# A change to a kernel

A Trainium2 kernel in raw Bass. Each change is traced through the code before it is run; then its result is given, and at the end why.

## The inputs

The reference program's inputs, by name, type and shape:

~~~text
L0_attn_hidden_states: float32 [2, 4096, 256]
L0_attn_W_in: float32 [256, 1288]
L0_attn_conv_w: float32 [768, 4]
L0_attn_conv_b: float32 [768]
L0_attn_dt_bias: float32 [8]
L0_attn_A_log: float32 [8]
L0_attn_D: float32 [8]
L0_attn_rms_w: float32 [512]
L0_attn_W_out: float32 [512, 256]
L0_attn_ln_g: float32 [256]
L0_attn_ln_b: float32 [256]
L0_ffn_weight: float32 [256, 256]
L0_ffn_aux_weight1: float32 [256, 256]
L0_ffn_aux_weight2: float32 [256, 256]
L0_ffn_bias: float32 [256]
~~~

## The kernel

This version passes the check below. Parts that the changes do not touch are left out, as marked.

~~~python
from contextlib import ExitStack
import numpy as np
import concourse.bass as bass
from concourse import mybir
F32 = mybir.dt.float32
F32R = mybir.dt.float32r
ALU = mybir.AluOpType
ACT = mybir.ActivationFunctionType
AXIS = mybir.AxisListType
P = 128
D = 256
DI = 512
H = 8
HD = DI // H
NS = 128
CONV = DI + 2 * NS
TAPS = 4
KD = D // P
KI = DI // P
CT = CONV // P
NG = CT // 2
Q = 2
HALO = TAPS - 1
PH = HALO + P
EPS = 1e-5
BIG = -1e30
BUF = 3
FB = D + H
ZC, CC, FC = 0, DI, DI + CONV
WC = FC + FB
GH = 4
GROUPS = Q * H // GH
LO = 32
LOG_TERMS = 6
SOFT_STEPS = LOG_TERMS + 5
def log1p_coefficients():
    w = (1 - np.cos(np.pi * (np.arange(64) + 0.5) / 64)) / 18
    s = np.sqrt(w)
    fit = np.polynomial.Chebyshev.fit(w, 2 * np.arctanh(s) / s, LOG_TERMS - 1, domain=[0, 1 / 9])
    return [float(c) for c in fit.convert(kind=np.polynomial.Polynomial).coef]
def program(nc, x, w_in, conv_w, conv_b, dt_bias, a_log, d_skip, rms_w, w_out, ln_g, ln_b,
            f1t, f2t, f3, f_bias, out):
    steps = x.shape[1] // P
# ... lines 44 to 46 left out
    with ExitStack() as ctx:
        def sb(name, shape, dt=F32):
            return ctx.enter_context(nc.sbuf_tensor(name, shape, dt))
        def sem(name):
            return ctx.enter_context(nc.semaphore(name))
        def sems(name, n):
            return [sem(f"{name}{i}") for i in range(n)]
        ring0, ring1, e_bank0, e_bank1, xt_bank, bg_bank, yoff_bank, yd_bank = [
            ctx.enter_context(nc.psum_tensor(n, [P, 512], F32))
            for n in ("ring0", "ring1", "e_bank0", "e_bank1", "xt_bank", "bg_bank", "yoff_bank", "yd_bank")]
        e_bank = [e_bank0, e_bank1]
        nw = KD * (DI + CONV + H)
        lay1 = sb("lay1", [P, 2 * Q * H * P])
        lay2 = sb("lay2", [P, 4 * Q * DI])
        win = lay1[:, 0:nw].rearrange("p (k n) -> p k n", k=KD)
        wh = sb("wh", [P, KD, WC], F32R)
        wl = sb("wl", [P, KD, WC], F32R)
        nf = KD * D
        nsel = 2 * H * P
        f1s = lay1[:, nw:nw + nf].rearrange("p (k n) -> p k n", k=KD)
        f2s = lay1[:, nw + nf:nw + 2 * nf].rearrange("p (k n) -> p k n", k=KD)
        sel = lay2[:, 0:nsel].rearrange("p (j t) -> p j t", t=P)
        mask = lay2[:, nsel:nsel + 4 * P].rearrange("p (j t) -> p j t", t=P)
        f3s = lay2[:, nsel + 4 * P:nsel + 4 * P + nf].rearrange("p (k n) -> p k n", k=KD)
        f23 = lay2[:, nsel + 4 * P + nf:nsel + 4 * P + 2 * nf].rearrange("p (k n) -> p k n", k=KD)
        at_g = nsel + 4 * P + 2 * nf
        sel_g = lay2[:, at_g:at_g + GROUPS * P].rearrange("p (g t) -> p g t", t=P)
        brow = sb("brow", [P, FB])
        bias_r = sb("bias_r", [P, FB], F32R)
        ones_r = sb("ones_r", [P, P], F32R)
        wo = sb("wo", [P, KI, D])
        rmsw = sb("rmsw", [P, KI])
        cw = sb("cw", [P, CT, TAPS])
        cb = sb("cb", [P, CT])
        a_neg = sb("a_neg", [P, Q * H])
        d_bc = sb("d_bc", [P, H])
        d_diag = sb("d_diag", [P, KI, P])
        lng = sb("lng", [P, D])
        lnb = sb("lnb", [P, D])
        ident = sb("ident", [P, P])
        ident_r = sb("ident_r", [P, P], F32R)
        ones = sb("ones", [P, P])
        upto = sb("upto", [P, P])
        after = sb("after", [P, P])
        mask_r = sb("mask_r", [P, 4 * P], F32R)
        sel_r = sb("sel_r", [P, GROUPS, P], F32R)
        own = sb("own", [P, GH])
        nhalf = sb("nhalf", [P, 2])
        xin = sb("xin", [P, BUF, Q, D])
        xn = sb("xn", [P, BUF, Q, D])
        xs = sb("xs", [P, BUF, CT, Q, P])
        gate = sb("gate", [P, BUF, Q, DI])
        res = sb("res", [P, BUF, Q, D])
        dts = sb("dts", [P, BUF, Q * H])
# ... lines 101 to 111 left out
        den = sb("den", [P, Q * H])
        rc = sb("rc", [P, Q * H])
        relu = sb("relu", [P, Q, H])
        sv = sb("sv", [P, Q * H])
        ww = sb("ww", [P, Q * H])
        pa = sb("pa", [P, Q * H])
        pb = sb("pb", [P, Q * H])
        a_wide = sb("a_wide", [P, P])
        w16 = sb("w16", [P, Q * H])
        ncs = sb("ncs", [P, Q * H])
        rows = sb("rows", [LO + Q * H, P], F32R)
        spread = sb("spread", [P, GH, P], F32R)
        xsb = sb("xsb", [P, Q, DI])
        xdt = sb("xdt", [P, Q, DI])
        xw = sb("xw", [P, Q, DI])
        btg = sb("btg", [P, Q, 2 * P])
        el, mm = (lay1[:, i * Q * H * P:(i + 1) * Q * H * P].rearrange("p (q h t) -> p q h t", q=Q, h=H)
                  for i in range(2))
        state = sb("state", [P, Q, DI])
        sdec = sb("sdec", [P, Q, DI])
        t1, yg = (lay2[:, i * Q * DI:(i + 1) * Q * DI].rearrange("p (q n) -> p q n", q=Q) for i in range(2))
        junk = sb("junk", [P, Q, DI])
        ss = sb("ss", [P, Q])
        sse = sb("sse", [P, Q])
        rr = sb("rr", [P, Q])
        yts = sb("yts", [P, Q, KI, P])
        hh = sb("hh", [P, Q, D])
# ... lines 139 to 143 left out
        s_gp = sem("s_gp")
# ... lines 145 to 159 left out
        c_in_psum, u_done = (sems(n, CT) for n in ("c_in_psum", "u_done"))
        th_done, xs_done = (sems(n, NG) for n in ("th_done", "xs_done"))
        tap_done = sems("tap_done", CT)
        halo_done, relu_done, ee_done = map(sem, ("halo_done", "relu_done", "ee_done"))
        soft = sem("soft")
        a_done, res_chain, res_done = map(sem, ("a_done", "res_chain", "res_done"))
        sums_in_psum, sums_read, rows_done, spread_done, w16_done, total_done = map(
            sem, ("sums_in_psum", "sums_read", "rows_done", "spread_done", "w16_done", "total_done"))
        (xt2_in_psum, xsb_done, xdt_done, xw_done, sdec_done, bg_in_psum, bg_read, yoff_in_psum, t1_done,
         st_in_psum, state_done, yd_in_psum, y_done, yg_done, ss_done, sse_done, rr_done, yt_in_psum, yts_done,
         o_in_psum, h_done, st2_done, mv2_done, ve2_done, rs2_done, hn_done, hg_done, out_done) = (
            sems(n, Q) for n in (
                "xt2_in_psum", "xsb_done", "xdt_done", "xw_done", "sdec_done", "bg_in_psum", "bg_read",
                "yoff_in_psum", "t1_done", "st_in_psum", "state_done", "yd_in_psum", "y_done", "yg_done",
                "ss_done", "sse_done", "rr_done", "yt_in_psum", "yts_done", "o_in_psum", "h_done", "st2_done",
                "mv2_done", "ve2_done", "rs2_done", "hn_done", "hg_done", "out_done"))
        e_in_psum, e_done, m_done = ([sems(f"{n}{q}_", 2) for q in range(Q)] for n in ("e_in_psum", "e_done", "m_done"))
        def begun(step):
            return not isinstance(step, int) or step >= 0
        def apart(eng):
            eng.sem_inc(s_apart, 1)
        def live(step):
            return not isinstance(step, int) or 0 <= step < steps
        def before(k, q):
            return (k, 0) if q else (k - 1, 1)
        first, last = BUF, (steps - 2) // BUF * BUF
        def passes(eng, one_pass):
            for k in range(-2, first):
                one_pass(k, k % BUF)
            with eng.Fori(first // BUF, last // BUF) as i:
                for b in range(BUF):
                    one_pass(i * BUF + b, b)
            for k in range(last, steps + 2):
                one_pass(k, k % BUF)
        def conv_bank(ct):
            return (ring0, ring0, ring1, ring1, ring0, ring1)[ct][:, 0:Q * PH].rearrange("p (q t) -> p q t", q=Q)
        def heads(ap):
            return ap.rearrange("p (h c) -> p h c", h=H)
        def per_head(ap):
            return ap.unsqueeze(2).to_broadcast([P, H, HD])
        def count16(k, b):
            if isinstance(k, int):
                return 16 * (k // BUF + 1)
            return (k - b) // BUF * 16 + 16
        block = ctx.enter_context(nc.Block())
        @block.sync
        def _(sp):
            for b in range(BUF):
                sp.sem_inc(stored[b], 16)
            def load(step, b, rows_at):
                sp.dma_start(xin[:, b], x_t[rows_at, :, :]).then_inc(x_loaded[b], 16)
# ... lines 211 to 223 left out
            for dst, src in loads:
                sp.dma_start(dst, src).then_inc(s_load, 16)
            sp.wait_ge(s_gp, 1)
            for row in (0, LO):
                sp.dma_start(brow[row:row + 1, 0:D], f_bias.rearrange("(a n) -> a n", a=1)).then_inc(s_load, 16)
                sp.dma_start(brow[row:row + 1, D:FB], dt_bias.rearrange("(a n) -> a n", a=1)).then_inc(s_load, 16)
            def rows_of(step):
                return slice(step * P, (step + 1) * P) if isinstance(step, int) else bass.ds(step * P, P)
            def one_pass(k, b, loads_on=True):
                b1 = (b + 1) % BUF
                if live(k + 1) and loads_on and live(k + 1 + BUF):
                    sp.wait_ge(res_done, k + 2)
                    load(k + 1 + BUF, b1, rows_of(k + 1 + BUF))
                if live(k - 1):
                    sp.wait_ge(out_done[0], k)
                    sp.wait_ge(out_done[1], k)
                    bo = (b - 1) % BUF
                    sp.dma_start(out_t[rows_of(k - 1), :, :], obuf[:, bo]).then_inc(stored[bo], 16)
# ... lines 242 to 249 left out
            for b in range(BUF):
                sp.wait_ge(stored[b], 16 + 16 * len(range(b, steps, BUF)))
        n_loads = 13 + 4
        @block.gpsimd
        def _(pool):
            g = nc.gpsimd
            g.memset(brow[:, :], 0.0).then_inc(s_gp, 1)
            g.memset(ident[:, :], 0.0).then_inc(s_gp, 1)
            g.memset(ones[:, :], 1.0).then_inc(s_gp, 1)
            g.memset(mask[:, :, :], 0.0).then_inc(s_gp, 1)
            g.memset(sel[:, :, :], 0.0).then_inc(s_gp, 1)
            g.memset(nhalf[:, :], -0.5).then_inc(s_gp, 1)
            g.memset(a_wide[:, :], 0.0).then_inc(s_gp, 1)
            g.memset(state[:, :, :], 0.0).then_inc(s_gp, 1)
            g.memset(xhl[:, 0, :, :, :, 0:HALO].bitcast(F32), 0.0).then_inc(halo_done, 1)
            pool.wait_ge(s_gp, 8)
            g.affine_select(out=ident[:, :], in_=ident[:, :], compare_op=ALU.not_equal, fill=1.0, base=0,
                            pattern=[[-1, P]], channel_multiplier=1).then_inc(s_gp, 1)
            g.affine_select(out=upto[:, :], in_=ones[:, :], compare_op=ALU.is_ge, fill=0.0, base=0,
                            pattern=[[1, P]], channel_multiplier=-1).then_inc(s_gp, 1)
            g.affine_select(out=after[:, :], in_=ones[:, :], compare_op=ALU.is_gt, fill=0.0, base=0,
                            pattern=[[-1, P]], channel_multiplier=1).then_inc(s_gp, 1)
            g.affine_select(out=mask[:, :, :], in_=mask[:, :, :], compare_op=ALU.is_ge, fill=BIG, base=0,
                            pattern=[[0, 4], [1, P]], channel_multiplier=-1).then_inc(s_gp, 1)
            g.affine_select(out=sel[:, :, :], in_=sel[:, :, :], compare_op=ALU.not_equal, fill=1.0, base=0,
                            pattern=[[-1, Q * H], [0, P]], channel_multiplier=1).then_inc(s_gp, 1)
            pool.wait_ge(s_gp, 13)
            g.affine_select(out=sel[:, :, :], in_=sel[:, :, :], compare_op=ALU.not_equal, fill=1.0, base=-LO,
                            pattern=[[-1, Q * H], [0, P]], channel_multiplier=1).then_inc(s_const, 1)
            pool.wait_ge(s_load, 16 * n_loads)
            pool.wait_ge(s_split, 1)
            def layer_norm_scale(k):
                pool.wait_ge(mv1_done, k + 1)
                apart(pool)
                g.tensor_scalar(ve1[:, :], mv1[:, :, 1], EPS, 1.0, ALU.add, ALU.mult).then_inc(ve1_done, 1)
                pool.wait_ge(ve1_done, k + 1)
                g.tensor_tensor(rs1[:, :], ve1[:, :], nhalf[:, :], ALU.pow).then_inc(rs1_done, 1)
            def halo(k, b):
                if not isinstance(k, int) or k > 0:
                    pool.wait_ge(xl_done, k)
                    apart(pool)
                    last_columns = xhl[:, (b - 1) % BUF].rearrange("p a k q t -> p (a k q) t")[:, :, P:PH]
                    g.tensor_copy(xhl[:, b].rearrange("p a k q t -> p (a k q) t")[:, :, 0:HALO], last_columns)\
                        .then_inc(halo_done, 1)
            def residual(k, b):
                pool.wait_ge(f_read[0], k + 1)
                pool.wait_ge(f_read[1], k + 1)
                if begun(k - BUF):
                    pool.wait_ge(out_done[0], k - BUF + 1)
                    pool.wait_ge(out_done[1], k - BUF + 1)
                g.tensor_tensor(res[:, b], xin[:, b], ft[:, :, :], ALU.add).then_inc(res_chain, 1)
            def residual_bias(k, b):
                pool.wait_ge(res_chain, k + 1)
                g.tensor_tensor(res[:, b], res[:, b], lnb[:, :].unsqueeze(1).to_broadcast([P, Q, D]), ALU.add)\
                    .then_inc(res_done, 1)
            def state_weights(k, b):
                pool.wait_ge(sums_read, k + 1)
                if begun(k - 1):
                    pool.wait_ge(xw_done[0], k)
                    pool.wait_ge(xw_done[1], k)
                g.tensor_tensor(w16[:, :], dts[:, b], exs[:, b, Q * H:2 * Q * H], ALU.mult).then_inc(w16_done, 1)
                g.tensor_tensor(exs[:, b, 2 * Q * H:3 * Q * H], exs[:, b, 0:Q * H], exs[:, b, Q * H:2 * Q * H], ALU.mult)\
                    .then_inc(total_done, 1)
            def spread_rows(k):
                pool.wait_ge(rows_done, k + 1)
                if begun(k - 1):
                    pool.wait_ge(e_in_psum[1][0], k)
                    pool.wait_ge(e_in_psum[1][1], k)
                n = LO + Q * H
                shape = [n, GH, P]
                g.tensor_tensor(spread[0:n], rows[:, :].bitcast(F32).unsqueeze(1).to_broadcast(shape),
                                own[0:n, :].unsqueeze(2).to_broadcast(shape), ALU.mult).then_inc(spread_done, 1)
            def scale_x(k, q):
                pool.wait_ge(xsb_done[q], k + 1)
                pool.wait_ge(w16_done, k + 1)
                g.tensor_tensor(heads(xw[:, q]), heads(xsb[:, q]), per_head(w16[:, q * H:(q + 1) * H]), ALU.mult)\
                    .then_inc(xw_done[q], 1)
            def x_times_dt(k, b, q):
                pool.wait_ge(xsb_done[q], k + 1)
                if begun(k - 1):
                    pool.wait_ge(yd_in_psum[q], k)
                g.tensor_tensor(heads(xdt[:, q]), heads(xsb[:, q]), per_head(dts[:, b, q * H:(q + 1) * H]), ALU.mult)\
                    .then_inc(xdt_done[q], 1)
            def decay_state(k, b, q):
                if begun(k - 1):
                    pool.wait_ge(state_done[q], k)
                pool.wait_ge(total_done, k + 1)
                g.tensor_tensor(heads(sdec[:, q]), heads(state[:, q]),
                                per_head(exs[:, b, 2 * Q * H + q * H:2 * Q * H + (q + 1) * H]), ALU.mult)\
                    .then_inc(sdec_done[q], 1)
            def rms_scale(k, q):
                pool.wait_ge(ss_done[q], k + 1)
                apart(pool)
                g.tensor_scalar(sse[:, q:q + 1], ss[:, q:q + 1], 1.0 / DI, EPS, ALU.mult, ALU.add).then_inc(sse_done[q], 1)
                pool.wait_ge(sse_done[q], k + 1)
                g.tensor_tensor(rr[:, q:q + 1], sse[:, q:q + 1], nhalf[:, 0:1], ALU.pow).then_inc(rr_done[q], 1)
            def last_norm_scale(k, q):
                pool.wait_ge(mv2_done[q], k + 1)
                apart(pool)
                g.tensor_scalar(ve2[:, q:q + 1], mv2[:, q, 1:2], EPS, 1.0, ALU.add, ALU.mult).then_inc(ve2_done[q], 1)
                pool.wait_ge(ve2_done[q], k + 1)
                g.tensor_tensor(rs2[:, q:q + 1], ve2[:, q:q + 1], nhalf[:, 0:1], ALU.pow).then_inc(rs2_done[q], 1)
            def output(k, b, q):
                pool.wait_ge(hn_done[q], k + 1)
                pool.wait_ge(stored[b], count16(k, b))
                g.tensor_tensor(obuf[:, b, q], hh[:, q], lng[:, :], ALU.mult).then_inc(hg_done[q], 1)
                pool.wait_ge(hg_done[q], k + 1)
                g.tensor_tensor(obuf[:, b, q], obuf[:, b, q], res[:, b, q], ALU.add).then_inc(out_done[q], 1)
            def one_pass(k, b):
# ... lines 359 to 370 left out
                if live(k - 1):
                    scale_x(k - 1, 1)
                if live(k + 1):
                    halo(k + 1, b1)
                if live(k - 1):
                    rms_scale(k - 1, 0)
                if live(k - 2):
                    output(k - 2, b1, 1)
                if live(k):
                    x_times_dt(k, b, 0)
                if live(k + 1):
                    residual(k + 1, b1)
                if live(k):
                    state_weights(k, b)
                    residual_bias(k, b)
                if live(k - 1):
                    rms_scale(k - 1, 1)
                if live(k):
                    decay_state(k, b, 0)
                    x_times_dt(k, b, 1)
                    scale_x(k, 0)
            passes(pool, one_pass)
        @block.vector
        def _(dve):
            v = nc.vector
            dve.wait_ge(s_load, 16 * n_loads)
            dve.wait_ge(s_an, 1)
            v.tensor_scalar(a_neg[:, :], a_neg[:, :], -1.0, None, ALU.mult).then_inc(s_split, 1)
            parts = [(win[:, :, 0:DI], ZC, DI, 1.0), (win[:, :, DI:DI + CONV], CC, CONV, 1.0),
                     (win[:, :, DI + CONV:DI + CONV + H], FC + D, H, 1.0)]
            for src, at, n, scale in (parts[0], parts[2]):
                v.tensor_scalar(wh[:, :, at:at + n], src, scale, None, ALU.mult).then_inc(s_high, 1)
            v.tensor_copy(bias_r[:, :], brow[:, :]).then_inc(s_high, 1)
            dve.wait_ge(s_const, 1)
            v.tensor_copy(ident_r[:, :], ident[:, :])
            v.tensor_copy(mask_r[:, :], mask[:, :, :].rearrange("p a t -> p (a t)"))
            v.tensor_reduce(sel_g[:, :, :], sel[:, :, :].rearrange("p (g j) t -> p g t j", j=GH), AXIS.X, ALU.add)
            v.tensor_reduce(own[:, :], sel[:, :, 0].rearrange("p (g j) -> p j g", j=GH), AXIS.X, ALU.add).then_inc(s_sel, 1)
            v.tensor_copy(ones_r[:, :], ones[:, :])
            v.tensor_copy(spread[:, :, :], a_wide[:, :].unsqueeze(1).to_broadcast([P, GH, P]))
            dve.wait_ge(s_high, 4)
            dve.wait_ge(s_sel, 1)
            v.tensor_copy(sel_r[:, :, :], sel_g[:, :, :])
            for src, at, n, scale in parts:
                for kd in range(KD):
                    v.scalar_tensor_tensor(out=wl[:, kd, at:at + n], in0=src[:, kd], scalar=scale,
                                           in1=wh[:, kd, at:at + n].bitcast(F32), op0=ALU.mult, op1=ALU.subtract)
            v.tensor_tensor(bias_r[LO:LO + 1, :], brow[LO:LO + 1, :], bias_r[LO:LO + 1, :].bitcast(F32), ALU.subtract)
            for ki in range(KI):
                for e in range(2):
                    part = slice(e * HD, (e + 1) * HD)
                    v.tensor_scalar(d_diag[part, ki], ident[part, :], d_bc[part, 2 * ki + e:2 * ki + e + 1], None, ALU.mult)
            for ki in range(KI):
                v.tensor_scalar(wo[:, ki], wo[:, ki], rmsw[:, ki:ki + 1], None, ALU.mult)
            for m, bank in enumerate((ring0, ring1)):
                dve.wait_ge(s_fhigh, m + 1)
                last = v.tensor_tensor(wl[:, m, FC:FC + D], bank[:, 0:D], wh[:, m, FC:FC + D].bitcast(F32), ALU.subtract)
            last.then_inc(s_split, 1)
            dve.wait_ge(s_split, 2)
            def norm_stats(k, b):
                dve.wait_ge(x_loaded[b], count16(k, b))
                for q in range(Q):
                    last = v.bn_stats(st1[:, q], xin[:, b, q])
                last.then_inc(st1_done, 1)
            def norm_mean_var(k):
                dve.wait_ge(st1_done, k + 1)
                apart(dve)
                for q in range(Q):
                    last = v.bn_aggr(mv1[:, q], st1[:, q])
                last.then_inc(mv1_done, 1)
            def norm_apply(k, b):
                if begun(k - BUF):
                    dve.wait_ge(h_done[1], k - BUF + 1)
                dve.wait_ge(rs1_done, k + 1)
                for q in range(Q):
                    last = v.tensor_scalar(xn[:, b, q], xin[:, b, q], mv1[:, q, 0:1], rs1[:, q:q + 1],
                                           ALU.subtract, ALU.mult)
                last.then_inc(xn_done, 1)
            def low_part(k, b):
                dve.wait_ge(xh_done, k + 1)
                high, low = (xhl[:, b, a, :, :, HALO:PH].rearrange("p k q t -> p (k q) t") for a in (0, 1))
                v.tensor_tensor(low, ring1[:, :].rearrange("p (j t) -> p j t", t=P), high.bitcast(F32), ALU.subtract)\
                    .then_inc(xl_done, 1)
            def tap(k, ct, t):
                if t == 0:
                    dve.wait_ge(u_done[ct], k + 1)
                else:
                    dve.wait_ge(tap_done[ct], HALO * k + t)
                v.scalar_tensor_tensor(out=u[:, ct], in0=conv_bank(ct)[:, :, t:t + P], scalar=cw[:, ct, t:t + 1],
                                       in1=u[:, ct], op0=ALU.mult, op1=ALU.add).then_inc(tap_done[ct], 1)
            def softplus(k, b, i):
                lead = logc[-1]
# ... lines 463 to 486 left out
                else:
                    twice = [P, 2, Q * H]
                    wide = a_wide[:, 0:2 * LO].rearrange("p (r n) -> p r n", r=2)[:, :, 0:Q * H]
                    v.tensor_tensor(wide, dts[:, b].unsqueeze(1).to_broadcast(twice),
                                    a_neg[:, :].unsqueeze(1).to_broadcast(twice), ALU.mult).then_inc(a_done, 1)
                    return
                ins.then_inc(soft, 1)
            def low_rows(k):
                dve.wait_ge(sums_read, k + 1)
                v.tensor_tensor(rows[LO:LO + Q * H, :], bg_bank[LO:LO + Q * H, 64:64 + P],
                                rows[LO:LO + Q * H, :].bitcast(F32), ALU.subtract).then_inc(rows_done, 1)
            def weigh(k, q, half):
                dve.wait_ge(e_done[q][half], k + 1)
                dve.wait_ge(bg_read[q], k + 1)
                hs = slice(4 * half, 4 * half + 4)
                v.tensor_tensor(mm[:, q, hs], el[:, q, hs], btg[:, q, P:2 * P].unsqueeze(1).to_broadcast([P, 4, P]),
                                ALU.mult).then_inc(m_done[q][half], 1)
            def scale_off(k, b, q):
                dve.wait_ge(yoff_in_psum[q], k + 1)
                v.tensor_tensor(heads(t1[:, q]), heads(yoff_bank[:, :]), per_head(exs[:, b, q * H:(q + 1) * H]), ALU.mult)\
                    .then_inc(t1_done[q], 1)
            def new_state(k, q):
                dve.wait_ge(st_in_psum[q], k + 1)
                dve.wait_ge(sdec_done[q], k + 1)
                v.tensor_tensor(state[:, q], xt_bank[:, :], sdec[:, q], ALU.add).then_inc(state_done[q], 1)
            def add_diag(k, q):
                dve.wait_ge(yd_in_psum[q], k + 1)
                dve.wait_ge(t1_done[q], k + 1)
                v.tensor_tensor(yd_bank[:, :], yd_bank[:, :], t1[:, q], ALU.add).then_inc(y_done[q], 1)
            def apply_gate(k, b, q):
                dve.wait_ge(y_done[q], k + 1)
                v.tensor_tensor(yg[:, q], yd_bank[:, :], gate[:, b, q], ALU.mult).then_inc(yg_done[q], 1)
            def last_h(k, b, q):
                if begun(k - 1):
                    dve.wait_ge(hg_done[q], k)
                dve.wait_ge(o_in_psum[q], k + 1)
                dve.wait_ge(rr_done[q], k + 1)
                v.scalar_tensor_tensor(out=hh[:, q], in0=yoff_bank[:, 0:D], scalar=rr[:, q:q + 1], in1=xn[:, b, q],
                                       op0=ALU.mult, op1=ALU.add).then_inc(h_done[q], 1)
            def last_stats(k, q):
                dve.wait_ge(h_done[q], k + 1)
                v.bn_stats(st2[:, q], hh[:, q]).then_inc(st2_done[q], 1)
            def last_mean_var(k, q):
                dve.wait_ge(st2_done[q], k + 1)
                apart(dve)
                v.bn_aggr(mv2[:, q], st2[:, q]).then_inc(mv2_done[q], 1)
            def last_apply(k, q):
                dve.wait_ge(rs2_done[q], k + 1)
                v.tensor_scalar(hh[:, q], hh[:, q], mv2[:, q, 0:1], rs2[:, q:q + 1], ALU.subtract, ALU.mult)\
                    .then_inc(hn_done[q], 1)
# ... lines 537 to 625 left out
        def _(act):
            s = nc.scalar
            act.wait_ge(s_load, 16 * n_loads)
            s.activation(a_neg[:, :], a_neg[:, :], ACT.Exp).then_inc(s_an, 1)
            s.activation(wh[:, :, CC:CC + CONV], win[:, :, DI:DI + CONV], ACT.Copy).then_inc(s_high, 1)
            for m, bank in enumerate((ring0, ring1)):
                act.wait_ge(s_f23, m + 1)
                s.activation(f23[:, m, :], bank[:, 0:D], ACT.Copy).then_inc(s_f23s, 1)
            for m, bank in enumerate((ring0, ring1)):
                act.wait_ge(s_f123, m + 1)
                s.activation(wh[:, m, FC:FC + D], bank[:, 0:D], ACT.Copy).then_inc(s_fhigh, 1)
            act.wait_ge(s_split, 2)
            def high_part(k, b):
                act.wait_ge(xt_in_psum, k + 1)
                s.activation(xhl[:, b, 0, :, :, HALO:PH].rearrange("p k q t -> p (k q) t"),
                             ring1[:, :].rearrange("p (j t) -> p j t", t=P), ACT.Copy).then_inc(xh_done, 1)
            def branch(k, q):
                act.wait_ge(f_in_psum[q], k + 1)
                bank = (ring0, ring1)[q]
                if begun(k - 1):
                    act.wait_ge(res_chain, k)
                    act.wait_ge(a_done, k)
                s.activation(ft[:, q], bank[:, 0:D], ACT.Tanh)
                s.activation(relu[:, q], bank[:, D:FB], ACT.Relu)
                s.activation(vabs[:, q], bank[:, D:FB], ACT.Abs).then_inc(f_read[q], 1)
            def conv_in(k, ct):
                act.wait_ge(c_in_psum[ct], k + 1)
                if begun(k - 1):
                    act.wait_ge(xs_done[ct // 2], k)
                s.activation(u[:, ct], conv_bank(ct)[:, :, HALO:PH], ACT.Identity, bias=cb[:, ct:ct + 1],
                             scale=cw[:, ct, HALO:TAPS]).then_inc(u_done[ct], 1)
            def softplus_exp(k):
                act.wait_ge(f_read[0], k + 1)
                act.wait_ge(f_read[1], k + 1)
                s.activation(ee[:, :], vabs[:, :, :].rearrange("p q h -> p (q h)"), ACT.Exp, scale=-1.0)\
                    .then_inc(ee_done, 1)
            def conv_silu(k, b, c):
                act.wait_ge(tap_done[2 * c], HALO * (k + 1))
                act.wait_ge(tap_done[2 * c + 1], HALO * (k + 1))
                part = slice(2 * c, 2 * c + 2)
                s.activation(xs[:, b, part], u[:, part], ACT.Silu).then_inc(xs_done[c], 1)
            def z_silu(k, b, q):
                act.wait_ge(z_in_psum[q], k + 1)
                bank = (ring1, ring0)[q]
                s.activation(gate[:, b, q], bank[:, :], ACT.Silu).then_inc(gate_done[q], 1)
            def sums(k, b):
                act.wait_ge(sums_in_psum, k + 1)
                if begun(k - 1):
                    act.wait_ge(e_done[1][0], k)
                    act.wait_ge(e_done[1][1], k)
                    act.wait_ge(spread_done, k)
                s.activation(exs[:, b, 0:2 * Q * H], bg_bank[:, 0:2 * Q * H], ACT.Exp)
                s.mul(ncs[:, :], bg_bank[:, 0:Q * H], -1.0)
                s.activation(rows[:, :], bg_bank[0:LO + Q * H, 64:64 + P], ACT.Copy).then_inc(sums_read, 1)
            def x_tokens(k, q):
                act.wait_ge(xt2_in_psum[q], k + 1)
                s.activation(xsb[:, q], xt_bank[:, :], ACT.Copy).then_inc(xsb_done[q], 1)
            def b_and_g(k, q):
                if begun(k - 1):
                    act.wait_ge(st_in_psum[q], k)
                act.wait_ge(bg_in_psum[q], k + 1)
                s.activation(btg[:, q], bg_bank[:, 0:2 * P], ACT.Copy).then_inc(bg_read[q], 1)
            def decay(k, q, half):
                act.wait_ge(e_in_psum[q][half], k + 1)
                if begun(k - 1):
                    act.wait_ge(m_done[q][half], k)
                act.wait_ge(sums_read, k + 1)
                for j in range(4):
                    h = 4 * half + j
                    last = s.activation(el[:, q, h], e_bank[half][:, j * P:(j + 1) * P], ACT.Exp,
                                        bias=ncs[:, q * H + h:q * H + h + 1])
                last.then_inc(e_done[q][half], 1)
            def square(k, q):
                act.wait_ge(yg_done[q], k + 1)
                s.activation(junk[:, q], yg[:, q], ACT.Square, accum_out=ss[:, q:q + 1]).then_inc(ss_done[q], 1)
            def y_channels(k, q):
                act.wait_ge(yt_in_psum[q], k + 1)
                s.activation(yts[:, q].rearrange("p k t -> p (k t)"), yd_bank[:, :], ACT.Copy).then_inc(yts_done[q], 1)
            def one_pass(k, b):
                b1, b2 = (b + 1) % BUF, (b + 2) % BUF
                if live(k + 1):
# ... lines 707 to 752 left out
        def _(pe):
            mul, tr = nc.tensor.matmul, nc.tensor.transpose
            pe.wait_ge(s_load, 16 * n_loads)
            for m, bank in enumerate((ring0, ring1)):
                for kd in range(KD):
                    last = mul(bank[:, 0:D], f2s[:, kd, m * P:(m + 1) * P], f3s[:, kd], start=kd == 0, stop=kd == KD - 1)
                last.then_inc(s_f23, 1)
            pe.wait_ge(s_f23s, KD)
            for m, bank in enumerate((ring0, ring1)):
                for kd in range(KD):
                    last = mul(bank[:, 0:D], f1s[:, kd, m * P:(m + 1) * P], f23[:, kd], start=kd == 0, stop=kd == KD - 1)
                last.then_inc(s_f123, 1)
            pe.wait_ge(s_split, 2)
            def transpose_x(k, b):
                pe.wait_ge(xn_done, k + 1)
                if begun(k - 1):
                    pe.wait_ge(tap_done[5], HALO * k)
                for kd in range(KD):
                    for q in range(Q):
                        at = (kd * Q + q) * P
                        last = tr(ring1[:, at:at + P], xn[:, b, q, kd * P:(kd + 1) * P], ident[:, :])
                last.then_inc(xt_in_psum, 1)
            def split_products(out, pairs, first=True):
                n = len(pairs)
                for i, (a, c) in enumerate(pairs):
                    last = mul(out, a, c, start=first and i == 0, stop=i == n - 1)
                return last
# ... lines 780 to 800 left out
            def z_project(k, b, q):
                if q == 0:
                    pe.wait_ge(tap_done[3], HALO * (k + 1))
                else:
                    pe.wait_ge(tap_done[4], HALO * (k + 1))
                cols = slice(ZC, ZC + DI)
                pairs = []
                for kd in range(KD):
                    xh, xl = (xhl[:, b, a, kd, q, HALO:PH] for a in (0, 1))
                    pairs += [(xh, wh[:, kd, cols]), (xh, wl[:, kd, cols]), (xl, wh[:, kd, cols])]
                split_products((ring1, ring0)[q][:, :], pairs).then_inc(z_in_psum[q], 1)
            def branch_project(k, b, q):
# ... lines 813 to 820 left out
                for kd in range(KD):
                    xh, xl = (xhl[:, b, a, kd, q, HALO:PH] for a in (0, 1))
                    pairs += [(xh, wh[:, kd, cols]), (xh, wl[:, kd, cols]), (xl, wh[:, kd, cols])]
                split_products(bank, pairs, first=False).then_inc(f_in_psum[q], 1)
            def sums(k):
                pe.wait_ge(a_done, k + 1)
                if begun(k - 1):
                    pe.wait_ge(bg_read[1], k)
                n = Q * H
                mul(bg_bank[:, 0:n], upto[:, :], a_wide[:, 0:n], start=True, stop=True)
                mul(bg_bank[:, n:2 * n], after[:, :], a_wide[:, 0:n], start=True, stop=True)
                mul(bg_bank[:, 64:64 + P], a_wide[:, :], upto[:, :], start=True, stop=True).then_inc(sums_in_psum, 1)
            def x_tokens(k, b, q):
                pe.wait_ge(xs_done[0], k + 1)
                pe.wait_ge(xs_done[1], k + 1)
                if begun(k - 1):
                    pe.wait_ge(state_done[q], k)
                elif q == 1:
                    pe.wait_ge(xsb_done[0], k + 1)
                for ct in range(KI):
                    last = tr(xt_bank[:, ct * P:(ct + 1) * P], xs[:, b, ct, q], ident[:, :])
                last.then_inc(xt2_in_psum[q], 1)
            def b_and_g(k, b, q):
                if q == 0:
                    pe.wait_ge(rows_done, k + 1)
                else:
                    pe.wait_ge(bg_read[0], k + 1)
                pe.wait_ge(xs_done[2], k + 1)
                tr(bg_bank[:, 0:P], xs[:, b, KI, q], ident[:, :])
                mul(bg_bank[:, P:2 * P], xs[:, b, KI, q], xs[:, b, KI + 1, q], start=True, stop=True)\
                    .then_inc(bg_in_psum[q], 1)
            def exponents(k, q, half):
                pe.wait_ge(spread_done, k + 1)
                if begun(k - 1 + q):
                    pe.wait_ge(e_done[1 - q][half], k + q)
                bank = e_bank[half]
                mul(bank[:, :], ident_r[:, :], mask_r[:, :], start=True, stop=False)
                mul(bank[:, :], sel_r[:, 2 * q + half], spread[:, :, :].rearrange("p j t -> p (j t)"), start=False, stop=True)\
                    .then_inc(e_in_psum[q][half], 1)
            def y_off(k, b, q):
                kp, qp = before(*before(k, q))
                if begun(kp):
                    pe.wait_ge(h_done[qp], kp + 1)
                if begun(k - 1):
                    pe.wait_ge(state_done[q], k)
                pe.wait_ge(xs_done[2], k + 1)
                mul(yoff_bank[:, :], xs[:, b, KI + 1, q], state[:, q], start=True, stop=True).then_inc(yoff_in_psum[q], 1)
            def states(k, q):
                kn, qn = (k, 1) if q == 0 else (k + 1, 0)
                if live(kn):
                    pe.wait_ge(xsb_done[qn], kn + 1)
                else:
                    pe.wait_ge(state_done[0], k + 1)
                pe.wait_ge(xw_done[q], k + 1)
                pe.wait_ge(bg_read[q], k + 1)
                mul(xt_bank[:, :], btg[:, q, 0:P], xw[:, q], start=True, stop=True).then_inc(st_in_psum[q], 1)
            def y_skip(k, b, q):
                if begun(k - 1 + q):
                    pe.wait_ge(yts_done[1 - q], k + q)
                pe.wait_ge(xs_done[0], k + 1)
                pe.wait_ge(xs_done[1], k + 1)
                for ct in range(KI):
                    mul(yd_bank[:, ct * P:(ct + 1) * P], xs[:, b, ct, q], d_diag[:, ct], start=ct == 0, stop=False)
            def y_diag(k, q):
                pe.wait_ge(xdt_done[q], k + 1)
                for h in range(H):
                    if h % 4 == 0:
                        pe.wait_ge(m_done[q][h // 4], k + 1)
                    last = mul(yd_bank[:, h * HD:(h + 1) * HD], mm[:, q, h], xdt[:, q, h * HD:(h + 1) * HD],
                               start=False, stop=h == H - 1)
                last.then_inc(yd_in_psum[q], 1)
            def transpose_y(k, q):
                pe.wait_ge(yg_done[q], k + 1)
                for ki in range(KI):
                    last = tr(yd_bank[:, ki * P:(ki + 1) * P], yg[:, q, ki * P:(ki + 1) * P], ident[:, :])
                last.then_inc(yt_in_psum[q], 1)
            def out_project(k, q):
                pe.wait_ge(yts_done[q], k + 1)
                kn, qn = (k, 1) if q == 0 else (k + 1, 0)
                if live(kn):
                    pe.wait_ge(t1_done[qn], kn + 1)
                else:
                    pe.wait_ge(h_done[1 - q], k + 1)
                for ki in range(KI):
                    last = mul(yoff_bank[:, 0:D], yts[:, q, ki], wo[:, ki], start=ki == 0, stop=ki == KI - 1)
                last.then_inc(o_in_psum[q], 1)
            def one_pass(k, b):
                b1, b2, bo = (b + 1) % BUF, (b + 2) % BUF, (b - 1) % BUF
# ... lines 909 to 961 left out
def kernel(**inputs):
# ... lines 963 to 986 left out
    for name, value in laid_out.items():
        value = _np.ascontiguousarray(value)
        arrays[f"in_{name}_dram"] = value
        args.append(nc.dram_tensor(f"in_{name}_dram", value.shape, _mybir.dt.from_np(value.dtype), kind="ExternalInput").ap())
    args.append(nc.dram_tensor("out_0_dram", laid_out["x"].shape, _mybir.dt.float32, kind="ExternalOutput").ap())
# ... lines 992 to 995 left out
~~~

## The check

Each version is built for the chip and then run in the instruction-level simulator with its race detector on. The run must end, and the outputs must be finite and agree with the reference within bounds. A version can fail by a data race, a semaphore race, a deadlock, NaN or inf, wrong values, a read of memory that it has not written, or a refusal by the build. The simulator fills memory that was never written with NaN and refuses most reads of bytes that still belong to an earlier tile.

## Change 1, to the kernel above

~~~diff
--- before.py
+++ after.py
@@ -31,6 +31,7 @@
 GH = 4
 GROUPS = Q * H // GH
 LO = 32
+HALF = P // 2
 LOG_TERMS = 6
 SOFT_STEPS = LOG_TERMS + 5
 def log1p_coefficients():
@@ -84,11 +85,10 @@
         lng = sb("lng", [P, D])
         lnb = sb("lnb", [P, D])
         ident = sb("ident", [P, P])
-        ident_r = sb("ident_r", [P, P], F32R)
         ones = sb("ones", [P, P])
         upto = sb("upto", [P, P])
         after = sb("after", [P, P])
-        mask_r = sb("mask_r", [P, 4 * P], F32R)
+        minus_r = sb("minus_r", [P, GROUPS, GH, P], F32R)
         sel_r = sb("sel_r", [P, GROUPS, P], F32R)
         own = sb("own", [P, GH])
         nhalf = sb("nhalf", [P, 2])
@@ -118,15 +118,13 @@
         pb = sb("pb", [P, Q * H])
         a_wide = sb("a_wide", [P, P])
         w16 = sb("w16", [P, Q * H])
-        ncs = sb("ncs", [P, Q * H])
-        rows = sb("rows", [LO + Q * H, P], F32R)
+        rows = sb("rows", [P, P], F32R)
         spread = sb("spread", [P, GH, P], F32R)
         xsb = sb("xsb", [P, Q, DI])
         xdt = sb("xdt", [P, Q, DI])
         xw = sb("xw", [P, Q, DI])
         btg = sb("btg", [P, Q, 2 * P])
-        el, mm = (lay1[:, i * Q * H * P:(i + 1) * Q * H * P].rearrange("p (q h t) -> p q h t", q=Q, h=H)
-                  for i in range(2))
+        mm = lay1[:, 0:Q * H * P].rearrange("p (q h t) -> p q h t", q=Q, h=H)
         state = sb("state", [P, Q, DI])
         sdec = sb("sdec", [P, Q, DI])
         t1, yg = (lay2[:, i * Q * DI:(i + 1) * Q * DI].rearrange("p (q n) -> p q n", q=Q) for i in range(2))
@@ -269,11 +267,15 @@
                             pattern=[[1, P]], channel_multiplier=-1).then_inc(s_gp, 1)
             g.affine_select(out=after[:, :], in_=ones[:, :], compare_op=ALU.is_gt, fill=0.0, base=0,
                             pattern=[[-1, P]], channel_multiplier=1).then_inc(s_gp, 1)
-            g.affine_select(out=mask[:, :, :], in_=mask[:, :, :], compare_op=ALU.is_ge, fill=BIG, base=0,
-                            pattern=[[0, 4], [1, P]], channel_multiplier=-1).then_inc(s_gp, 1)
+            g.affine_select(out=mask[:, 0], in_=mask[:, 0], compare_op=ALU.is_ge, fill=BIG, base=0,
+                            pattern=[[1, P]], channel_multiplier=-1).then_inc(s_gp, 1)
+            g.affine_select(out=mask[:, 1], in_=mask[:, 1], compare_op=ALU.is_ge, fill=BIG, base=HALF,
+                            pattern=[[1, P]], channel_multiplier=-1).then_inc(s_gp, 1)
+            g.affine_select(out=mask[:, 2], in_=mask[:, 2], compare_op=ALU.not_equal, fill=1.0, base=-HALF,
+                            pattern=[[-1, P]], channel_multiplier=1).then_inc(s_gp, 1)
             g.affine_select(out=sel[:, :, :], in_=sel[:, :, :], compare_op=ALU.not_equal, fill=1.0, base=0,
                             pattern=[[-1, Q * H], [0, P]], channel_multiplier=1).then_inc(s_gp, 1)
-            pool.wait_ge(s_gp, 13)
+            pool.wait_ge(s_gp, 15)
             g.affine_select(out=sel[:, :, :], in_=sel[:, :, :], compare_op=ALU.not_equal, fill=1.0, base=-LO,
                             pattern=[[-1, Q * H], [0, P]], channel_multiplier=1).then_inc(s_const, 1)
             pool.wait_ge(s_load, 16 * n_loads)
@@ -317,7 +319,7 @@
                     pool.wait_ge(e_in_psum[1][1], k)
                 n = LO + Q * H
                 shape = [n, GH, P]
-                g.tensor_tensor(spread[0:n], rows[:, :].bitcast(F32).unsqueeze(1).to_broadcast(shape),
+                g.tensor_tensor(spread[0:n], rows[0:n, :].bitcast(F32).unsqueeze(1).to_broadcast(shape),
                                 own[0:n, :].unsqueeze(2).to_broadcast(shape), ALU.mult).then_inc(spread_done, 1)
             def scale_x(k, q):
                 pool.wait_ge(xsb_done[q], k + 1)
@@ -402,15 +404,21 @@
                 v.tensor_scalar(wh[:, :, at:at + n], src, scale, None, ALU.mult).then_inc(s_high, 1)
             v.tensor_copy(bias_r[:, :], brow[:, :]).then_inc(s_high, 1)
             dve.wait_ge(s_const, 1)
-            v.tensor_copy(ident_r[:, :], ident[:, :])
-            v.tensor_copy(mask_r[:, :], mask[:, :, :].rearrange("p a t -> p (a t)"))
+            low, high = slice(0, HALF), slice(HALF, P)
+            v.tensor_scalar(minus_r[low, :, :, :], sel[low, :, :].rearrange("p (g j) t -> p g j t", j=GH), -1.0, None, ALU.mult)
+            v.tensor_copy(minus_r[high, :, :, :].rearrange("p g j t -> p (g j) t"),
+                          mask[high, 1].unsqueeze(1).to_broadcast([HALF, Q * H, P]))
+            v.tensor_copy(rows[low, :], a_wide[low, :])
+            v.tensor_copy(rows[high, :], mask[high, 2])
             v.tensor_reduce(sel_g[:, :, :], sel[:, :, :].rearrange("p (g j) t -> p g t j", j=GH), AXIS.X, ALU.add)
             v.tensor_reduce(own[:, :], sel[:, :, 0].rearrange("p (g j) -> p j g", j=GH), AXIS.X, ALU.add).then_inc(s_sel, 1)
             v.tensor_copy(ones_r[:, :], ones[:, :])
-            v.tensor_copy(spread[:, :, :], a_wide[:, :].unsqueeze(1).to_broadcast([P, GH, P]))
+            v.tensor_copy(spread[low, :, :], a_wide[low, :].unsqueeze(1).to_broadcast([HALF, GH, P]))
+            v.tensor_copy(spread[high, :, :], mask[high, 0].unsqueeze(1).to_broadcast([HALF, GH, P]))
             dve.wait_ge(s_high, 4)
             dve.wait_ge(s_sel, 1)
-            v.tensor_copy(sel_r[:, :, :], sel_g[:, :, :])
+            v.tensor_copy(sel_r[low, :, :], sel_g[low, :, :])
+            v.tensor_copy(sel_r[high, :, :], ident[high, :].unsqueeze(1).to_broadcast([HALF, GROUPS, P]))
             for src, at, n, scale in parts:
                 for kd in range(KD):
                     v.scalar_tensor_tensor(out=wl[:, kd, at:at + n], in0=src[:, kd], scalar=scale,
@@ -498,9 +506,11 @@
             def weigh(k, q, half):
                 dve.wait_ge(e_done[q][half], k + 1)
                 dve.wait_ge(bg_read[q], k + 1)
+                if begun(k - 1):
+                    dve.wait_ge(yd_in_psum[q], k)
                 hs = slice(4 * half, 4 * half + 4)
-                v.tensor_tensor(mm[:, q, hs], el[:, q, hs], btg[:, q, P:2 * P].unsqueeze(1).to_broadcast([P, 4, P]),
-                                ALU.mult).then_inc(m_done[q][half], 1)
+                v.tensor_tensor(mm[:, q, hs], e_bank[half][:, :].rearrange("p (j t) -> p j t", t=P),
+                                btg[:, q, P:2 * P].unsqueeze(1).to_broadcast([P, 4, P]), ALU.mult).then_inc(m_done[q][half], 1)
             def scale_off(k, b, q):
                 dve.wait_ge(yoff_in_psum[q], k + 1)
                 v.tensor_tensor(heads(t1[:, q]), heads(yoff_bank[:, :]), per_head(exs[:, b, q * H:(q + 1) * H]), ALU.mult)\
@@ -671,30 +681,24 @@
             def sums(k, b):
                 act.wait_ge(sums_in_psum, k + 1)
                 if begun(k - 1):
-                    act.wait_ge(e_done[1][0], k)
-                    act.wait_ge(e_done[1][1], k)
+                    act.wait_ge(e_in_psum[1][0], k)
+                    act.wait_ge(e_in_psum[1][1], k)
                     act.wait_ge(spread_done, k)
                 s.activation(exs[:, b, 0:2 * Q * H], bg_bank[:, 0:2 * Q * H], ACT.Exp)
-                s.mul(ncs[:, :], bg_bank[:, 0:Q * H], -1.0)
-                s.activation(rows[:, :], bg_bank[0:LO + Q * H, 64:64 + P], ACT.Copy).then_inc(sums_read, 1)
+                s.activation(rows[0:LO + Q * H, :], bg_bank[0:LO + Q * H, 64:64 + P], ACT.Copy).then_inc(sums_read, 1)
             def x_tokens(k, q):
                 act.wait_ge(xt2_in_psum[q], k + 1)
                 s.activation(xsb[:, q], xt_bank[:, :], ACT.Copy).then_inc(xsb_done[q], 1)
             def b_and_g(k, q):
                 if begun(k - 1):
                     act.wait_ge(st_in_psum[q], k)
+                    act.wait_ge(m_done[q][0], k)
+                    act.wait_ge(m_done[q][1], k)
                 act.wait_ge(bg_in_psum[q], k + 1)
                 s.activation(btg[:, q], bg_bank[:, 0:2 * P], ACT.Copy).then_inc(bg_read[q], 1)
             def decay(k, q, half):
                 act.wait_ge(e_in_psum[q][half], k + 1)
-                if begun(k - 1):
-                    act.wait_ge(m_done[q][half], k)
-                act.wait_ge(sums_read, k + 1)
-                for j in range(4):
-                    h = 4 * half + j
-                    last = s.activation(el[:, q, h], e_bank[half][:, j * P:(j + 1) * P], ACT.Exp,
-                                        bias=ncs[:, q * H + h:q * H + h + 1])
-                last.then_inc(e_done[q][half], 1)
+                s.activation(e_bank[half][:, :], e_bank[half][:, :], ACT.Exp).then_inc(e_done[q][half], 1)
             def square(k, q):
                 act.wait_ge(yg_done[q], k + 1)
                 s.activation(junk[:, q], yg[:, q], ACT.Square, accum_out=ss[:, q:q + 1]).then_inc(ss_done[q], 1)
@@ -852,9 +856,9 @@
             def exponents(k, q, half):
                 pe.wait_ge(spread_done, k + 1)
                 if begun(k - 1 + q):
-                    pe.wait_ge(e_done[1 - q][half], k + q)
+                    pe.wait_ge(m_done[1 - q][half], k + q)
                 bank = e_bank[half]
-                mul(bank[:, :], ident_r[:, :], mask_r[:, :], start=True, stop=False)
+                mul(bank[:, :], rows[:, :], minus_r[:, 2 * q + half].rearrange("p j t -> p (j t)"), start=True, stop=False)
                 mul(bank[:, :], sel_r[:, 2 * q + half], spread[:, :, :].rearrange("p j t -> p (j t)"), start=False, stop=True)\
                     .then_inc(e_in_psum[q][half], 1)
             def y_off(k, b, q):
~~~

### Trace

1. The diff, hunk by hunk.
- `HALF = P // 2` = 64.
- `ident_r`, `mask_r` go; `minus_r` [128, 4, 4, 128] F32R comes.
- `ncs`, `el` go; `rows` grows from 48 to 128 partitions; `mm` moves from `lay1[:, 2048:4096]` to `lay1[:, 0:2048]`.
- GpSimd: one mask select becomes three (`mask[:, 0..2]`); the `s_gp` wait goes 13 to 15.
- `spread_rows` reads `rows[0:n]`, n = 48.
- VectorE setup fills low and high halves of `minus_r`, `rows`, `spread`, `sel_r`.
- `weigh` reads `e_bank[half]` and gains `yd_in_psum[q] >= k`.
- ScalarE `sums` waits on `e_in_psum[1][*]` instead of `e_done[1][*]`, drops `ncs`, writes `rows[0:48]`.
- ScalarE `b_and_g` gains two `m_done[q]` waits.
- `decay` is one in-place Exp on the bank, with two waits removed.
- `exponents` waits on `m_done[1 - q][half]`; its first matmul is `rows` by `minus_r`.

2. `s_gp`: 8 memsets, then selects on ident, upto, after, three masks, sel: 8 + 7 = 15, equal to the wait. `wait_ge(s_gp, 8)` stands between `memset(mask)` and the selects, which write disjoint slices. `s_const` rises after the wait for 15, so `dve.wait_ge(s_const, 1)` covers mask, sel, ident and the zeroed `a_wide`.

3. Space per partition. Added: `minus_r` 4·4·128·4 = 8192 B. Removed: 512 + 2048 + 64 = 2624 B. `rows` stays 512 B. Net +5568 B; declarations are left out, so the total cannot be formed.

4. Masks, with the convention fixed by `upto` (keep where base + mult·p + pattern·t compares true, else fill).
- `mask[:, 0]`: 0 where t ≥ p, else BIG.
- `mask[:, 1]`: 64 − p + c ≥ 0, so 0 where c ≥ p − 64, else BIG.
- `mask[:, 2]`: p − 64 − c ≠ 0 keeps 0, so 1 at c = p − 64.

5. Values of the bank, out[s, (j, t)], h = 4g + j, g = 2q + half. A matmul gives lhsT.T @ rhs.
- First matmul, partitions 0..63: `sel[p, h, :]` is 1 at p = h and p = 32 + h, so `minus_r` picks −(rows[h, s] + rows[32 + h, s]). In the old code rows 0..15 and 32..47 were summed for cs[t] through `sel_g` and `own`; the same sum here gives −cs[s] at the same precision. That replaces `bias=ncs`.
- First matmul, partitions 64..127: rows[p, s] = 1 at s = p − 64, so for s < 64 it adds mask1[s + 64, t]: 0 if t ≥ s, else BIG. For s ≥ 64 it adds 0.
- Second matmul, low: sel_g[p, g] · rows[p, t] · own[p, j] = cs[t], as before. High: ident[p, s] gives mask0[s, t] for s ≥ 64, and 0 for s < 64.
- Sum: cs[t] − cs[s] + causal mask, one BIG at most per element. 0 · (−1e30) is finite, and exp(−1e30) = 0. The value equals the old `el`.

6. Is every partition of the matmul operands written first? `rows[0:64]` and `spread[0:64]` get zeros from `a_wide`, the high halves get masks. The loop rewrites only 0:48, so 48..63 stay 0 and 64..127 stay constant. `minus_r` and `sel_r` are filled in both halves. These writes precede `last.then_inc(s_split, 1)` on VectorE, and ScalarE and TensorE wait `s_split >= 2`. The setup read of `a_wide[low]` is on the engine that later writes it, ahead of `dve.wait_ge(s_split, 2)`. `sel_g[low]` is read after `s_sel`.

7. Legality. New setup operations have one SBUF input, start at partition 0 or 64, span 64 partitions and have at most three free dims. `rows` as stationary is [128, 128] F32R, moving N = 512, one bank. Its writers all write the F32R view. The in-place Exp writes fp32, a 4-byte type, to PSUM. `weigh` has one PSUM input and `btg` in SBUF; the Trainium skill, "PSUM — Partial Sum Buffer", allows VectorE one PSUM tensor input. That page also says ScalarE writes leave the written-bits alone, and `start=True` on the next first matmul clears the bank's bits, so the Exp results are overwritten.

8. `e_bank[half]`, three engines in turn. exponents(0,0): k − 1 + q = −1, no wait; `e_in_psum[0]` = 1; decay; `e_done[0]` = 1; weigh; `m_done[0]` = 1. exponents(0,1) waits `m_done[0][half] >= 1`. exponents(1,0) waits `m_done[1][half] >= 1`. exponents(5,1) waits `m_done[0] >= 6`, raised by weigh(5,0). The last step follows the same formula. Each user waits for the completion of the previous one, so no bank collision arises.

9. `rows` has a new reader, TensorE. Read after write: `spread_done >= k + 1` follows `rows_done`, which follows `sums_read`. Write after read: ScalarE sums(k) waits `e_in_psum[1][0]` and `[1][1] >= k`. The q = 0 matmuls of step k − 1 are covered too: exponents(k−1,1,half) waited `m_done[0][half] >= k`, which follows them. `low_rows(k)` waits `sums_read >= k + 1`, later still.

10. Removed waits in `decay`. `sums_read` guarded `ncs`, now gone. `m_done[q][half] >= k` guarded `el`. `btg[:, q]` against weigh(k−1) is now closed directly by `act.wait_ge(m_done[q][0], k)` and `[1]`. The write of `mm[:, q]` against y_diag(k−1,q) is closed by `yd_in_psum[q] >= k`, on its last matmul; matmuls complete in program order per the Trainium skill, "TensorE: Matmul & The Clock Gate". Did `e_done[1]` in `sums` guard `exs[:, b]`? Its readers are `scale_off`, `state_weights` and `decay_state` of step k − 3, not `decay`. `spread_done >= k` remains, and the swap shortens the chain by one hop at step k − 1; the exact cover lies in `one_pass`, left out.

11. `mm` now overlays `win` (2·776·… = 2·1288 = 2576 columns, 0:2576). Readers of `win`: VectorE setup before `s_split`, and ScalarE's copy, counted in `s_high >= 4`, which VectorE waits for. weigh(0) comes after both.

12. Can the new waits form a cycle? exponents(k,1) now needs weigh(k,0), which needs `e_done[0]`, `bg_read[0] >= k + 1` and `yd_in_psum[0] >= k`. A hang would come if TensorE issued exponents(k,1) before b_and_g(k,0), or if VectorE placed something before weigh(k,0) that depends on later TensorE work. Likewise exponents(k+1,0) against weigh(k,1). Old decay(k+1,0) already needed only weigh(k,0), so this is tighter. The printed waits alone hold no cycle, as each points to an earlier (k, q); the issue orders are in `one_pass`, left out.

13. Weighing. No fault follows from the printed lines: values match, counts match, operands are initialised. Open points are the issue order in step 12 and the space total in step 3. The riskiest new access is TensorE overwriting `e_bank[half]` after VectorE's read, closed by `pe.wait_ge(m_done[1 - q][half], k + q)`. The forecast is a pass, with a deadlock the likeliest alternative.

Verdict before the run: it passes the check (chance of passing: 69 in 100).

### Result

The version passed the check.

## Why change 1 passed

A near version produced NaN or inf:

~~~text
NonfiniteError: dt.float32@e_bank1_set:[[512, 128], [1, 512]]_acted has 22516 nonfinite elements, 34.356689453125%
~~~

From that version to this one (the hunks that bear on the fault; 8 others are left out):

~~~diff
--- before.py
+++ after.py
@@ -24,4 +24,5 @@
 PH = HALO + P
 EPS = 1e-5
+BIG = -1e30
 BUF = 3
 FB = D + H
@@ -31,4 +32,5 @@
 GROUPS = Q * H // GH
 LO = 32
+HALF = P // 2
 LOG_TERMS = 6
 SOFT_STEPS = LOG_TERMS + 5
@@ -264,7 +268,13 @@
             g.affine_select(out=after[:, :], in_=ones[:, :], compare_op=ALU.is_gt, fill=0.0, base=0,
                             pattern=[[-1, P]], channel_multiplier=1).then_inc(s_gp, 1)
+            g.affine_select(out=mask[:, 0], in_=mask[:, 0], compare_op=ALU.is_ge, fill=BIG, base=0,
+                            pattern=[[1, P]], channel_multiplier=-1).then_inc(s_gp, 1)
+            g.affine_select(out=mask[:, 1], in_=mask[:, 1], compare_op=ALU.is_ge, fill=BIG, base=HALF,
+                            pattern=[[1, P]], channel_multiplier=-1).then_inc(s_gp, 1)
+            g.affine_select(out=mask[:, 2], in_=mask[:, 2], compare_op=ALU.not_equal, fill=1.0, base=-HALF,
+                            pattern=[[-1, P]], channel_multiplier=1).then_inc(s_gp, 1)
             g.affine_select(out=sel[:, :, :], in_=sel[:, :, :], compare_op=ALU.not_equal, fill=1.0, base=0,
                             pattern=[[-1, Q * H], [0, P]], channel_multiplier=1).then_inc(s_gp, 1)
-            pool.wait_ge(s_gp, 11)
+            pool.wait_ge(s_gp, 15)
             g.affine_select(out=sel[:, :, :], in_=sel[:, :, :], compare_op=ALU.not_equal, fill=1.0, base=-LO,
                             pattern=[[-1, Q * H], [0, P]], channel_multiplier=1).then_inc(s_const, 1)
@@ -317,7 +327,4 @@
                 g.tensor_tensor(heads(xw[:, q]), heads(xsb[:, q]), per_head(w16[:, q * H:(q + 1) * H]), ALU.mult)\
                     .then_inc(xw_done[q], 1)
-            def mask_g(k, q):
-                pool.wait_ge(bg_read[q], k + 1)
-                g.tensor_tensor(btg[:, q, P:2 * P], btg[:, q, P:2 * P], upto[:, :], ALU.mult).then_inc(g_done[q], 1)
             def x_times_dt(k, b, q):
                 pool.wait_ge(xsb_done[q], k + 1)
@@ -400,13 +405,19 @@
             v.tensor_copy(bias_r[:, :], brow[:, :]).then_inc(s_high, 1)
             dve.wait_ge(s_const, 1)
-            v.tensor_scalar(minus_r[:, :, :], sel[:, :, :].rearrange("p (g j) t -> p g (j t)", j=GH), -1.0, None, ALU.mult)
-            v.tensor_copy(rows[:, :], a_wide[:, :])
+            low, high = slice(0, HALF), slice(HALF, P)
+            v.tensor_scalar(minus_r[low, :, :, :], sel[low, :, :].rearrange("p (g j) t -> p g j t", j=GH), -1.0, None, ALU.mult)
+            v.tensor_copy(minus_r[high, :, :, :].rearrange("p g j t -> p (g j) t"),
+                          mask[high, 1].unsqueeze(1).to_broadcast([HALF, Q * H, P]))
+            v.tensor_copy(rows[low, :], a_wide[low, :])
+            v.tensor_copy(rows[high, :], mask[high, 2])
             v.tensor_reduce(sel_g[:, :, :], sel[:, :, :].rearrange("p (g j) t -> p g t j", j=GH), AXIS.X, ALU.add)
             v.tensor_reduce(own[:, :], sel[:, :, 0].rearrange("p (g j) -> p j g", j=GH), AXIS.X, ALU.add).then_inc(s_sel, 1)
             v.tensor_copy(ones_r[:, :], ones[:, :])
-            v.tensor_copy(spread[:, :, :], a_wide[:, :].unsqueeze(1).to_broadcast([P, GH, P]))
+            v.tensor_copy(spread[low, :, :], a_wide[low, :].unsqueeze(1).to_broadcast([HALF, GH, P]))
+            v.tensor_copy(spread[high, :, :], mask[high, 0].unsqueeze(1).to_broadcast([HALF, GH, P]))
             dve.wait_ge(s_high, 4)
             dve.wait_ge(s_sel, 1)
-            v.tensor_copy(sel_r[:, :, :], sel_g[:, :, :])
+            v.tensor_copy(sel_r[low, :, :], sel_g[low, :, :])
+            v.tensor_copy(sel_r[high, :, :], ident[high, :].unsqueeze(1).to_broadcast([HALF, GROUPS, P]))
             for src, at, n, scale in parts:
                 for kd in range(KD):
@@ -495,11 +506,10 @@
             def weigh(k, q, half):
                 dve.wait_ge(e_done[q][half], k + 1)
-                dve.wait_ge(g_done[q], k + 1)
+                dve.wait_ge(bg_read[q], k + 1)
                 if begun(k - 1):
                     dve.wait_ge(yd_in_psum[q], k)
                 hs = slice(4 * half, 4 * half + 4)
-                v.scalar_tensor_tensor(out=mm[:, q, hs], in0=e_bank[half][:, :].rearrange("p (j t) -> p j t", t=P), scalar=1.0,
-                                       in1=btg[:, q, P:2 * P].unsqueeze(1).to_broadcast([P, 4, P]),
-                                       op0=ALU.min, op1=ALU.mult).then_inc(m_done[q][half], 1)
+                v.tensor_tensor(mm[:, q, hs], e_bank[half][:, :].rearrange("p (j t) -> p j t", t=P),
+                                btg[:, q, P:2 * P].unsqueeze(1).to_broadcast([P, 4, P]), ALU.mult).then_inc(m_done[q][half], 1)
             def scale_off(k, b, q):
                 dve.wait_ge(yoff_in_psum[q], k + 1)
~~~

The most fragile place is the in-place `ACT.Exp` on `e_bank[half]`. Without the mask its argument is cs[t] − cs[s], and `a_neg` makes cs fall along the chunk, so the argument is positive for t < s. The check allows no inf on the way, so the argument must be kept from overflowing before the Exp, as the mask in the bank does here.

It gets there through partitions 64..127 of the two matmuls. `rows[high]` (`mask[high, 2]`) times `minus_r[high]` (`mask[high, 1]`) adds `BIG` for s < 64. `sel_r[high]` (`ident`) times `spread[high]` (`mask[high, 0]`) adds it for s ≥ 64. The loop rewrites only partitions 0..47, so these constants survive.

The near version had no `BIG`. It masked `btg` with `upto` in `mask_g` and clamped with `ALU.min` in `weigh`, neither of which changes the Exp's argument. The message names `e_bank1` with the suffix `_acted`, likely that Exp: 22516 of 128·512 = 65536 elements. Positions with t < s number 4·8128 = 32512, which bounds that count.

The rule comes from the check and the message; the Trainium skill, "ScalarE: Activation LUTs", agrees that exp overflows far positive. On a chip the clamp might have hidden the inf (not run). The simulator pass settles nothing about the chip.

The trace in hindsight. The conclusions held, but one reason in step 12 is false: not each printed wait points to an earlier (k, q). `states` waits for `xsb_done[qn]` and `out_project` for `t1_done[qn]` of the next (k, q), and `weigh` waits for `e_done` of the same one; only the new waits all point back. Step 7's span of 64 partitions fits only the new VectorE operations, as the three GpSimd mask selects span 128, and the `2·776·…` in step 11 leaves out `DI`. Step 5 decided it: it derived cs[t] − cs[s] plus one `BIG` per masked element before the Exp, which is what the near version lacked. It did not say that the unmasked argument overflows, and step 13 ranked the bank overwrite as the riskiest access, not the mask. The counts hold: 8 + 7 = 15, 8192 − 2624 = 5568, 2·1288 = 2576. Step 3 rested on left-out declarations; steps 10 and 12 rested on the left-out `one_pass`. The result settles these for the simulator: the build found space, the tighter `m_done` waits formed no cycle, and no race on `exs` was reported.

To carry over. When a change moves the causal mask or the subtraction around an Exp of cumulative-sum differences, work out the Exp's argument at the masked positions for every range of s. The argument must be kept from overflowing before the Exp, as the large negative term does here; a clamp or a zero factor afterwards leaves inf in the intermediate, which this check rejects.
